# A change to a kernel

A Trainium2 kernel in raw Bass. Each change is traced through the code before it is run; then its result is given, and at the end why.

## The inputs

The reference program's inputs, by name, type and shape:

~~~text
x: float32 [8, 1024, 512]
ctx_512: float32 [8, 64, 256]
g_xattn: float32 [1]
g_ffn: float32 [1]
L0_xattn_Wq: float32 [512, 512]
L0_xattn_bq: float32 [512]
L0_xattn_Wk: float32 [256, 512]
L0_xattn_bk: float32 [512]
L0_xattn_Wv: float32 [256, 512]
L0_xattn_bv: float32 [512]
L0_xattn_Wo: float32 [512, 512]
L0_xattn_bo: float32 [512]
L0_ffn_ternary_weight: int32 [512, 512]
L0_ffn_bias: float32 [512]
L0_ffn_act_scale: float32 []
~~~

## The kernel

This version passes the check below. Parts that the changes do not touch are left out, as marked.

~~~python
from contextlib import ExitStack
import concourse.bass as bass
from concourse import mybir
P = 128
D = 512
HEADS = 16
DK = D // HEADS
B, L, KEYS, DI = 8, 1024, 64, 256
GT = 512
T = GT // P
G = B * L // GT
GPB = L // GT
C = D // P
HPC = P // DK
PAIRS = HEADS // 2
CI = DI // P
# ... lines 17 to 29 stand in the diff
I32 = mybir.dt.int32
ALU = mybir.AluOpType
# ... lines 32 to 36 left out
def has(g):
    return not isinstance(g, int) or 0 <= g < G
def build(nc, x, ctx_in, g_x, g_f, wq, bq, wk, bk, wv, bv, wo, bo, wt, bias, act_scale, out):
    x_g = x.rearrange("b (g p t) d -> (b g) p t d", g=GPB, p=P)
    out_g = out.rearrange("b (g p t) d -> (b g) p t d", g=GPB, p=P)
    with ExitStack() as ctx:
        def sb(name, shape, dt):
            return ctx.enter_context(nc.sbuf_tensor(name, shape, dt))
        def sem(name):
            return ctx.enter_context(nc.semaphore(name))
        ps_score = ctx.enter_context(nc.psum_tensor("ps_score", [P, 2, 1024], F32))
        ps_proj = ctx.enter_context(nc.psum_tensor("ps_proj", [P, 2, 512], F32))
        ps_tr = ctx.enter_context(nc.psum_tensor("ps_tr", [P, 2, 512], F32))
        x_in = sb("x_in", [P, 2, T, D], F32)
# ... lines 51 to 54 left out
        qT_hi = sb("qT_hi", [P, C, GT], F16)
        qT_lo = sb("qT_lo", [P, C, GT], F16)
        q_hilo = sb("q_hilo", [P, PAIRS, GT], F16)
        q_max = sb("q_max", [P, PAIRS, GT], F16)
        nmax = sb("nmax", [P, T, HEADS], BF16)
        nmaxT = sb("nmaxT", [HEADS, GT], F16)
        p32 = sb("p32", [P, 2, 2 * GT], F32)
# ... lines 62 to 82 left out
        wq_hi = sb("wq_hi", [P, C, D], F16)
        wq_lo = sb("wq_lo", [P, C, D], F16)
        wo_hi = sb("wo_hi", [P, C, D], F16)
        wo_lo = sb("wo_lo", [P, C, D], F16)
        wt_T = sb("wt_T", [P, C, D], BF16)
        kT_hi = sb("kT_hi", [P, C, B * KEYS], F16)
        kT_lo = sb("kT_lo", [P, C, B * KEYS], F16)
        v_all = sb("v_all", [P, B, D], F16)
        kb_hi2 = sb("kb_hi", [P, 2, PAIRS, P], F16)
        kb_lo2 = sb("kb_lo", [P, 2, PAIRS, P], F16)
        vb_hi2 = sb("vb_hi", [P, 2, PAIRS, VW], F16)
        vb_lo2 = sb("vb_lo", [P, 2, PAIRS, VW], F16)
        kb_hi, kb_lo, vb_hi, vb_lo = ([block_[:, bank, :, :] for bank in range(2)]
                                      for block_ in (kb_hi2, kb_lo2, vb_hi2, vb_lo2))
# ... lines 97 to 106 stand in the diff
        gate = sb("gate", [P, 2], F32)
        consts = sb("consts", [P, 4], F32)
        wq32 = y[:, :, :]
        wo32 = att[:, :, :]
        wk32 = pT_lo[:, 0:4, :].bitcast(F32).rearrange("p a b -> p (a b)").rearrange("p (k n) -> p k n", k=CI)
# ... lines 112 to 118 stand in the diff
        wv_hi, wv_lo = yq[:, 0:2, :].bitcast(F16), yq[:, 2:4, :].bitcast(F16)
        wtb = yqT[:, :, :, :].rearrange("p t c n -> p t (c n)")
        v2_hi, v2_lo = (res[:, 1, i:i + 2, :].bitcast(F16).rearrange("p a (m n) -> p (a m) n", m=2)
                        for i in (0, 2))
        x_loaded = [sem("x_loaded0"), sem("x_loaded1")]
        res_loaded = [sem("res_loaded0"), sem("res_loaded1")]
# ... lines 125 to 134 stand in the diff
            sem(n) for n in ("wk_hi_ready", "wk_ready", "wv_hi_ready", "wv_ready"))
        v_moved, split_seen = sem("v_moved"), sem("split_seen")
# ... lines 137 to 146 stand in the diff
            sem(n) for n in ("xn_ready", "xn_hi_ready", "xn_split", "xnT_ready"))
        q_projected, qT_hi_ready, qT_ready = (sem(n) for n in ("q_projected", "qT_hi_ready", "qT_ready"))
        kb_ready, vb_ready = sem("kb_ready"), sem("vb_ready")
        max_scored, max_ready, max_transposed, maxT_ready = (
            sem(n) for n in ("max_scored", "max_ready", "max_transposed", "maxT_ready"))
        q_placed, max_spread, queries_seen = sem("q_placed"), sem("max_spread"), sem("queries_seen")
        scored, p32_ready, p_hi_ready, p_ready, p_last_ready = (
            sem(n) for n in ("scored", "p32_ready", "p_hi_ready", "p_ready", "p_last_ready"))
        pv_done, rden_ready, att_ready = sem("pv_done"), sem("rden_ready"), sem("att_ready")
        att_transposed, attT_hi_ready, attT_ready = (
            sem(n) for n in ("att_transposed", "attT_hi_ready", "attT_ready"))
        res_biased, wo_done, x1_ready = sem("res_biased"), sem("wo_done"), sem("x1_ready")
        nmean2_done, sq2_done, ve2_done, rstd2_done, a2_done, ln2_done = (
            sem(n) for n in ("nmean2_done", "sq2_done", "ve2_done", "rstd2_done", "a2_done", "ln2_done"))
        y_ready, yq_ready = sem("y_ready"), sem("yq_ready")
# ... lines 162 to 167 stand in the diff
                    step(LOOP_START + n + 4 * it, (LOOP_START + n) // 2 + 2 * it, (LOOP_START + n) % 2,
                         (LOOP_START + n) // 2 % 2)
            for s in range(LOOP_END, LAST_STEP + 1):
# ... lines 171 to 197 stand in the diff
                    sp.sem_inc(split_seen, 1)
                    tiles = slice(2 * n, 2 * n + 2)
                    sp.dma_start(xnT[:, slot, tiles, :, :, :].rearrange("p t h c n -> p (t h c) n"),
                                 xn_hilo[:, tiles, :, :].rearrange("p t h d -> p (t h d)"),
                                 transpose=True).then_inc(xnT_ready, 16)
            def transpose_yq(g, n):
                sp.wait_ge(yq_ready, 2 * g + n + 1)
                sp.sem_inc(split_seen, 1)
# ... lines 206 to 208 left out
            def place_queries(s, n):
                sp.wait_ge(qT_ready, C * (s + 1) + 2 * n + 2)
# ... lines 211 to 226 stand in the diff
                        sp.dma_start(dst[h * KEYS:(h + 1) * KEYS, :, h * (DK + 1):h * (DK + 1) + DK],
                                     v_all[row:row + KEYS, bass.ts(b, 1), :]
                                     .rearrange("p o (a e d) -> p (o a) e d", e=2, d=DK)[:, :, h, :]).then_inc(vb_ready, 16)
            def step(s, b, slot, bank):
                if has(s + 3):
                    sp.wait_ge(xn_ready, T * (s + 2))
                    sp.dma_start(x_in[:, 1 - slot, :, :], x_g[s + 3]).then_inc(x_loaded[1 - slot], 16)
# ... lines 234 to 246 stand in the diff
                    if has(s - 1):
                        transpose_yq(s - 1, n)
                    if has(s + 1):
                        place_queries(s, n)
                if has(s - 1):
                    sp.wait_ge(out_ready, T * s)
                    sp.dma_start(out_g[s - 1], res[:, 1 - slot, :, :]).then_inc(out_stored[1 - slot], 16)
# ... lines 254 to 269 stand in the diff
            run_steps(sp, step)
            sp.wait_ge(out_stored[1], 16 * (B1 + 1))
            sp.dma_start(res[:, 1, :, :], x_g[G1]).then_inc(res_loaded[1], 16)
# ... lines 273 to 286 left out
        def _(pe):
            def split_mm(dst, pairs, k0, k1):
                for n, (lhsT, rhs) in enumerate(pairs):
                    last = pe.matmul(dst, lhsT, rhs, start=k0 and n == 0, stop=k1 and n == len(pairs) - 1)
                return last
            def project_q(g, s, slot, c, ks=range(C)):
# ... lines 293 to 298 left out
                elif has(g - 1):
                    pe.wait_ge(qT_ready, C * (g - 1) + c + 3)
# ... lines 301 to 303 left out
                for k in ks:
                    high, low = (xnT[:, slot, :, i, k, :] for i in range(2))
                    last = split_mm(ps_proj[:, c % 2, :],
                                    ((wq_hi[:, k, cs], high), (wq_hi[:, k, cs], low), (wq_lo[:, k, cs], high)),
                                    k == 0, k == C - 1)
                if ks[-1] == C - 1:
                    last.then_inc(q_projected, 1)
            def score_for_max(s, b, bank, t):
                if t >= 2:
# ... lines 313 to 319 stand in the diff
                    last = pe.matmul(ps_score[:, t % 2, p * P:(p + 1) * P], q_hilo[:, p, t * P:(t + 1) * P],
                                     kb_hi[bank][:, p, :], start=True, stop=True)
                last.then_inc(max_scored, 1)
            def transpose_max(s):
                if has(s - 1):
                    pe.wait_ge(attT_ready, T * (s - 1) + 3)
                pe.wait_ge(max_ready, T * (s + 1))
                for t in range(T):
                    last = pe.transpose(ps_tr[:, 0, 0:2 * P].bitcast(BF16)[0:HEADS, t * P:(t + 1) * P],
                                        nmax[:, t, :], identb[:, :])
                last.then_inc(max_transposed, 1)
            def score(s, bank, c):
                if c >= 2:
                    pe.wait_ge(p_hi_ready, C * s + c - 1)
                else:
                    pe.wait_ge(max_ready, T * s + c + 3)
                pe.wait_ge(max_spread, C * s + c + 1)
                for j in range(2):
                    p = 2 * c + j
                    dst = ps_score[:, c % 2, j * GT:(j + 1) * GT]
                    pe.matmul(dst, kb_hi[bank][:, p, :], q_hilo[:, p, :], start=True, stop=False)
                    last = pe.matmul(dst, kb_lo[bank][:, p, :], q_max[:, p, :], start=False, stop=True)
                last.then_inc(scored, 1)
# ... lines 343 to 392 left out
            def step(s, b, slot, bank):
# ... lines 394 to 411 left out
                for n in range(2):
                    score(s, bank, 2 * n)
                    score(s, bank, 2 * n + 1)
                    project_q(s + 1, s, 1 - slot, n + 1)
                project_q(s + 1, s, 1 - slot, C - 1)
                for t in range(T):
                    if has(s - 1):
                        feed_forward(s - 1, s, t)
                    if has(s):
# ... lines 421 to 427 stand in the diff
                    last = pe.transpose(ps_score[:, 0, k * 512 + r * P:k * 512 + (r + 1) * P],
                                        ctx32[:, r, k * P:(k + 1) * P], ident[:, :])
            last.then_inc(ctx_transposed, 1)
# ... lines 431 to 438 stand in the diff
                for k in range(CI):
                    pairs = (((wk_hi[:, k, cs], ctxT_hi[:, k, :]), (wk_hi[:, k, cs], ctxT_lo[:, k, :]),
# ... lines 441 to 488 stand in the diff
            transpose_att(G0, 2)
            transpose_att(G0, 3)
# ... lines 491 to 519 left out
        def _(act):
            def copy(dst, src, scale=1.0):
                return nc.scalar.activation(dst, src, ACT.Copy, scale=scale)
            def normalise(g, slot, t):
                if t == 0:
                    act.wait_ge(ln1_done, T * (g + 1))
                n = T * g + t - 1
                if not isinstance(n, int) or n > 0:
                    act.wait_ge(xn_split, n)
                nc.scalar.activation(xn[:, t % 2, :], x_in[:, slot, t, :], ACT.Identity, scale=rstd1[:, slot, t:t + 1],
                                     bias=nb1[:, slot, t:t + 1]).then_inc(xn_ready, 1)
            def high_xn(g, t):
                if t == 0 and has(g - 1):
                    act.wait_ge(xnT_ready, 32 * g)
                act.wait_ge(xn_ready, T * g + t + 1)
                copy(xn_hilo[:, t, 0, :], xn[:, t % 2, :]).then_inc(xn_hi_ready, 1)
# ... lines 536 to 546 stand in the diff
                    act.wait_ge(p_ready, (C - 1) * s + c - 1)
                elif has(s - 1):
# ... lines 549 to 552 left out
                nc.scalar.activation(p32[:, c % 2, :], ps_score[:, c % 2, :], ACT.Exp, scale=SM_SCALE,
                                     bias=PSCALE_LN).then_inc(p32_ready, 1)
                nc.scalar.activation(pT_hi[:, 2 * c:2 * c + 2, :].rearrange("p a n -> p (a n)"), ps_score[:, c % 2, :],
                                     ACT.Exp, scale=SM_SCALE, bias=PSCALE_LN).then_inc(p_hi_ready, 1)
# ... lines 557 to 574 left out
            def step(s, b, slot, bank):
# ... lines 576 to 600 left out
                probabilities(s, 2)
                scaled_norm2(s - 1, 1 - slot, 3)
                probabilities(s, 3)
                high_qT(s + 1, 2)
                high_qT(s + 1, 3)
# ... lines 606 to 661 stand in the diff
            high_attT(G0, 2)
            high_attT(G0, 3)
            deviation2(G0, 0, 0)
            deviation2(G0, 0, 1)
            max_rows(G1)
# ... lines 667 to 687 left out
        def _(dve):
            V = nc.vector
            links = [0]
            def link(ins):
                links[0] += 1
                ins.then_inc(chain, 1)
                dve.wait_ge(chain, links[0])
            def variance(g):
                dve.wait_ge(st1_done, T * (g + 1))
                dve.sem_inc(stats_seen, 1)
                for t in range(T):
                    V.bn_aggr(mv1[:, t, :], st1[:, t, :]).then_inc(mv1_done, 1)
                dve.wait_ge(mv1_done, T * (g + 1))
                V.tensor_scalar(ve1[:, :], mv1[:, :, 1], EPS, None, ALU.add).then_inc(ve1_done, 1)
            def stats1(b1, slot, t):
                if t == 0:
                    dve.wait_ge(x_loaded[slot], 16 * b1)
                V.bn_stats(st1[:, t, :], x_in[:, slot, t, :]).then_inc(st1_done, 1)
            def low_p_last(s):
                dve.wait_ge(p_hi_ready, C * (s + 1))
                V.tensor_tensor(pT_lo[:, PAIRS - 2:PAIRS, :].rearrange("p a n -> p (a n)"), p32[:, (C - 1) % 2, :],
                                pT_hi[:, PAIRS - 2:PAIRS, :].rearrange("p a n -> p (a n)"),
                                ALU.subtract).then_inc(p_last_ready, 1)
            def shift1(g, slot):
                dve.wait_ge(rstd1_done, g + 1)
                for t in range(T):
                    V.tensor_scalar(nb1[:, slot, t:t + 1], mv1[:, t, 0:1], rstd1[:, slot, t:t + 1], -1.0,
# ... lines 715 to 721 stand in the diff
                V.tensor_reduce(nmax[:, t, :], ps_score[:, t % 2, :].rearrange("p (h k) -> p h k", k=KEYS),
                                AX_X, ALU.max, negate=True).then_inc(max_ready, 1)
            def add_attention(g, slot, t):
                dve.wait_ge(res_biased, T * g + t + 1)
                dve.wait_ge(wo_done, T * g + t + 1)
                V.scalar_tensor_tensor(out=res[:, slot, t, :], in0=ps_proj[:, t % 2, :], scalar=consts[:, 0:1],
                                       in1=res[:, slot, t, :], op0=ALU.mult, op1=ALU.add,
                                       accum_out=sum2[:, t:t + 1]).then_inc(x1_ready, 1)
            def mean2(g, t):
                dve.wait_ge(x1_ready, T * g + t + 1)
                V.tensor_scalar(nmean2[:, t:t + 1], sum2[:, t:t + 1], -1.0 / D, None, ALU.mult).then_inc(nmean2_done, 1)
            def variance2(g, n):
                dve.wait_ge(sq2_done, T * g + 2 * n + 2)
                V.tensor_scalar(ve2[:, 2 * n:2 * n + 2], sq2[:, 2 * n:2 * n + 2], 1.0 / D, EPS,
                                ALU.mult, ALU.add).then_inc(ve2_done, 1)
            def spread_max(s, c):
                dve.wait_ge(maxT_ready, s + 1)
                V.tensor_copy(q_max[64:64 + HEADS, 2 * c:2 * c + 2, :],
                              nmaxT[:, :].unsqueeze(1).broadcast_to([HEADS, 2, GT])).then_inc(max_spread, 1)
# ... lines 741 to 771 left out
            def step(s, b, slot, bank):
# ... lines 773 to 806 left out
                low_p_last(s)
                low_qT(s + 1, 3)
                for t in range(T):
                    add_ffn(s - 1, 1 - slot, t)
                    if t == 1 and has(s + 3):
                        shift1(s + 3, 1 - slot)
# ... lines 813 to 897 stand in the diff
                    shift1(3, 1)
# ... lines 899 to 950 left out
        def _(pool):
            gp = nc.gpsimd
            def rsqrt1(g, slot):
                pool.wait_ge(ve1_done, g + 1)
                gp.tensor_tensor(rstd1[:, slot, :], ve1[:, :], half[:, :], ALU.pow).then_inc(rstd1_done, 1)
# ... lines 956 to 959 left out
            def low_xn(g, t):
                pool.wait_ge(xn_hi_ready, T * g + t + 1)
                gp.tensor_tensor(xn_hilo[:, t, 1, :], xn[:, t % 2, :], xn_hilo[:, t, 0, :],
                                 ALU.subtract).then_inc(xn_split, 1)
# ... lines 964 to 980 left out
            def step(s, b, slot, bank):
# ... lines 982 to 994 left out
                if has(s + 3):
                    rsqrt1(s + 3, 1 - slot)
# ... lines 997 to 1000 left out
                    bias_x(s, b, slot, t)
# ... lines 1002 to 1035 stand in the diff
            for t in range(T):
                low_xn(2, t)
# ... lines 1038 to 1046 stand in the diff
            clip_y(G0, 0)
            low_p(G1, 1)
# ... lines 1049 to 1064 left out
def kernel(**inputs):
# ... lines 1066 to 1069 left out
    arrays, args = {}, []
    for name in INPUTS:
# ... lines 1072 to 1078 stand in the diff
    args.append(nc.dram_tensor("out_x", (B, L, D), F32, kind="ExternalOutput").ap())
    build(nc, *args)
    r = run_bass_kernel_spmd(nc, [arrays], core_ids=[0])
    return r.results[0]["out_x"]
~~~

## The check

Each version is built for the chip and then run in the instruction-level simulator with its race detector on. The run must end, and the outputs must be finite and agree with the reference within bounds. A version can fail by a data race, a semaphore race, a deadlock, NaN or inf, wrong values, a read of memory that it has not written, or a refusal by the build. The simulator fills memory that was never written with NaN and refuses most reads of bytes that still belong to an earlier tile.

## Change 1, to the kernel above

~~~diff
--- before.py
+++ after.py
@@ -17,13 +17,16 @@
 VW = 2 * DK + 2
 WSCALE = 16.0
 PSCALE_LN = 6 * 0.6931471805599453
-SM_SCALE = float(DK) ** -0.5 / WSCALE
+SSCALE = WSCALE * WSCALE
+SM_SCALE = float(DK) ** -0.5 / SSCALE
 EPS = 1e-5
 QB = 127.0
 MAGIC = 12582912.0
 FMAX = 3.0e38
 Q_MOVES = 16 * 12
 K_MOVES = 16 * 3 * HPC
+Q_HILO_MOVES = 16 * 8
+K_HI_MOVES = 16 * 2 * HPC
 F32 = mybir.dt.float32
 F16 = mybir.dt.float16
 BF16 = mybir.dt.bfloat16
@@ -97,10 +100,9 @@
         ident = sb("ident", [P, P], F32)
         identb = sb("identb", [P, P], BF16)
         half = sb("half", [P, T], F32)
-        bq_c = sb("bq_c", [P, C], F32)
-        bk_c = sb("bk_c", [P, C], F32)
-        bq16 = sb("bq16", [P, C], F32)
-        bv_b = sb("bv_b", [P, D], F32)
+        bqk_c = sb("bqk_c", [P, 2, C], F32)
+        bqk16 = sb("bqk16", [P, 2, C], F32)
+        bv_c = sb("bv_c", [P, C], F32)
         bo_b = sb("bo_b", [P, D], F32)
         bias_b = sb("bias_b", [P, D], F32)
         sc_in = sb("sc_in", [P, 3], F32)
@@ -112,7 +114,7 @@
         wv32 = pT_lo[:, 4:8, :].bitcast(F32).rearrange("p a b -> p (a b)").rearrange("p (k n) -> p k n", k=CI)
         wt32 = pT_hi[:, :, :].bitcast(I32).rearrange("p a b -> p (a b)").rearrange("p (k n) -> p k n", k=C)
         ctx32 = p32[:, 0, :].rearrange("p (r n) -> p r n", r=C)
-        kv32 = p32[:, 1, :].rearrange("p (a n) -> p a n", a=2)
+        bv_hi, bv_lo = (p32[:, 1, i:i + 256].bitcast(F16).rearrange("p (k n) -> p k n", k=C) for i in (0, 256))
         ctxT_hi = attT_hi[:, 0:CI, :]
         ctxT_lo = attT_hi[:, CI:C, :]
         wk_hi, wk_lo = attT_lo[:, 0:2, :], attT_lo[:, 2:4, :]
@@ -125,10 +127,12 @@
         out_stored = [sem("out_stored0"), sem("out_stored1")]
         ctx_loaded, wk_loaded, wv_loaded, wq_loaded, wo_loaded, wt_loaded = (
             sem(n) for n in ("ctx_loaded", "wk_loaded", "wv_loaded", "wq_loaded", "wo_loaded", "wt_loaded"))
-        bk_loaded, bv_loaded, small_loaded = sem("bk_loaded"), sem("bv_loaded"), sem("small_loaded")
+        x0_loaded = [sem("x0_loaded0"), sem("x0_loaded1")]
+        bqk_loaded, small_loaded = sem("bqk_loaded"), sem("small_loaded")
+        kb_first, q_first = [sem("kb_first0"), sem("kb_first1")], [sem("q_first0"), sem("q_first1")]
         masks_zeroed, masks_ready, half_ready = sem("masks_zeroed"), sem("masks_ready"), sem("half_ready")
         zeroed, gates_ready, chain = sem("zeroed"), sem("gates_ready"), sem("chain")
-        bq16_ready = sem("bq16_ready")
+        bqk16_ready, bv_ready, bv_projected = sem("bqk16_ready"), sem("bv_ready"), sem("bv_projected")
         wq_hi_ready, wq_ready, wo_hi_ready, wo_ready = (
             sem(n) for n in ("wq_hi_ready", "wq_ready", "wo_hi_ready", "wo_ready"))
         wk_hi_ready, wk_ready, wv_hi_ready, wv_ready = (
@@ -137,10 +141,9 @@
         stats_seen, rounded_seen = sem("stats_seen"), sem("rounded_seen")
         ctx_transposed, ctxT_hi_ready, ctxT_ready = (
             sem(n) for n in ("ctx_transposed", "ctxT_hi_ready", "ctxT_ready"))
-        kv_projected, kv32_ready, kv_hi_ready, kv_split = (
-            sem(n) for n in ("kv_projected", "kv32_ready", "kv_hi_ready", "kv_split"))
+        kv_projected, kv_hi_ready, kv_split = (sem(n) for n in ("kv_projected", "kv_hi_ready", "kv_split"))
         wtb_ready, wt_transposed, wt_ready = (sem(n) for n in ("wtb_ready", "wt_transposed", "wt_ready"))
-        biases_ready = sem("biases_ready")
+        biases_ready, bias_ready = sem("biases_ready"), sem("bias_ready")
         st1_done, mv1_done, ve1_done, rstd1_done, ln1_done = (
             sem(n) for n in ("st1_done", "mv1_done", "ve1_done", "rstd1_done", "ln1_done"))
         xn_ready, xn_hi_ready, xn_split, xnT_ready = (
@@ -162,6 +165,8 @@
         y_rounded, yqT_ready = sem("y_rounded"), [sem("yqT_ready0"), sem("yqT_ready1")]
         x1_biased, ffn_done, out_ready = sem("x1_biased"), sem("ffn_done"), sem("out_ready")
         block = ctx.enter_context(nc.Block())
+        def kv_bank(n):
+            return ps_score[:, 1 - n % C // 2, n % 2 * 512:(n % 2 + 1) * 512]
         def run_steps(engine, step):
             with engine.Fori(0, (LOOP_END - LOOP_START) // 4) as it:
                 for n in range(4):
@@ -171,27 +176,28 @@
                 step(s, s // 2, s % 2, s // 2 % 2)
         @block.sync
         def _(sp):
+            for n in range(2):
+                sp.dma_start(x_in[:, 0, 2 * n:2 * n + 2, :], x_g[0][:, 2 * n:2 * n + 2, :]).then_inc(x0_loaded[n], 16)
             sp.dma_start(ctx32, ctx_in.rearrange("b k n -> (b k) n")
                          .rearrange("(r p) n -> p r n", p=P)).then_inc(ctx_loaded, 16)
             sp.dma_start(wk32, wk.rearrange("(k p) n -> p k n", p=P)).then_inc(wk_loaded, 16)
-            sp.dma_start(bk_c[:, :], bk).then_inc(bk_loaded, 16)
-            sp.dma_start(x_in[:, 0, :, :], x_g[0]).then_inc(x_loaded[0], 16)
-            sp.dma_start(wv32, wv.rearrange("(k p) n -> p k n", p=P)).then_inc(wv_loaded, 16)
-            sp.dma_start(bv_b[:, :], bv.rearrange("(a b) -> a b", a=1).partition_broadcast(P)).then_inc(bv_loaded, 16)
+            sp.dma_start(bqk_c[:, 0, :], bq).then_inc(bqk_loaded, 16)
+            sp.dma_start(bqk_c[:, 1, :], bk).then_inc(bqk_loaded, 16)
             sp.dma_start(wq32, wq.rearrange("(k p) n -> p k n", p=P)).then_inc(wq_loaded, 16)
             sp.dma_start(x_in[:, 1, :, :], x_g[1]).then_inc(x_loaded[1], 16)
-            for dst, src in ((bq_c[:, :], bq),
+            sp.dma_start(wv32, wv.rearrange("(k p) n -> p k n", p=P)).then_inc(wv_loaded, 16)
+            sp.dma_start(wt32, wt.rearrange("(k p) n -> p k n", p=P)).then_inc(wt_loaded, 16)
+            sp.dma_start(wo32, wo.rearrange("(k p) n -> p k n", p=P)).then_inc(wo_loaded, 16)
+            for dst, src in ((bv_c[:, :], bv),
                              (sc_in[:, 0:1], g_x.rearrange("(a b) -> a b", a=1).partition_broadcast(P)),
                              (sc_in[:, 1:2], g_f.rearrange("(a b) -> a b", a=1).partition_broadcast(P)),
                              (sc_in[:, 2:3], act_scale.partition_broadcast(P)),
                              (bo_b[:, :], bo.rearrange("(a b) -> a b", a=1).partition_broadcast(P)),
                              (bias_b[:, :], bias.rearrange("(a b) -> a b", a=1).partition_broadcast(P))):
                 sp.dma_start(dst, src).then_inc(small_loaded, 16)
-            sp.dma_start(wt32, wt.rearrange("(k p) n -> p k n", p=P)).then_inc(wt_loaded, 16)
-            sp.dma_start(wo32, wo.rearrange("(k p) n -> p k n", p=P)).then_inc(wo_loaded, 16)
             for slot in range(2):
                 sp.sem_inc(out_stored[slot], 16)
-            sp.wait_ge(zeroed, 6)
+            sp.sem_inc(x_loaded[0], 16)
             def transpose_xn(g, slot):
                 for n in range(2):
                     sp.wait_ge(xn_split, T * g + 2 * n + 2)
@@ -211,16 +217,23 @@
                 if has(s):
                     sp.sem_inc(queries_seen, 1)
                     sp.wait_ge(scored, C * s + 2 * n + 2)
-                for dst, row, src in ((q_hilo, 0, qT_hi), (q_hilo, 64, qT_lo), (q_max, 0, qT_hi)):
-                    for j in range(2):
-                        sp.dma_start(dst[row:row + 64, 4 * n + j:4 * n + j + 3:2, :],
-                                     src[64 * j:64 * j + 64, 2 * n:2 * n + 2, :]).then_inc(q_placed, 16)
+                for dst, row, src in QUERY_PARTS:
+                    move_queries(dst, row, src, n, q_placed)
+            QUERY_PARTS = ((q_hilo, 0, qT_hi), (q_hilo, 64, qT_lo), (q_max, 0, qT_hi))
+            def move_queries(dst, row, src, n, placed):
+                for j in range(2):
+                    sp.dma_start(dst[row:row + 64, 4 * n + j:4 * n + j + 3:2, :],
+                                 src[64 * j:64 * j + 64, 2 * n:2 * n + 2, :]).then_inc(placed, 16)
+            def key_parts(bank):
+                return (kb_hi[bank], 0, kT_hi), (kb_hi[bank], 64, kT_hi), (kb_lo[bank], 0, kT_lo)
             def place_keys(b, bank):
-                for dst, row, src in ((kb_hi[bank], 0, kT_hi), (kb_hi[bank], 64, kT_hi), (kb_lo[bank], 0, kT_lo)):
-                    for j in range(HPC):
-                        row_j = row + j % 2 * DK
-                        sp.dma_start(dst[row_j:row_j + DK, j // 2:PAIRS:2, j % 2 * KEYS:(j % 2 + 1) * KEYS],
-                                     src[j * DK:(j + 1) * DK, :, bass.ts(b, KEYS)]).then_inc(kb_ready, 16)
+                for dst, row, src in key_parts(bank):
+                    move_keys(dst, row, src, b, kb_ready)
+            def move_keys(dst, row, src, b, placed):
+                for j in range(HPC):
+                    row_j = row + j % 2 * DK
+                    sp.dma_start(dst[row_j:row_j + DK, j // 2:PAIRS:2, j % 2 * KEYS:(j % 2 + 1) * KEYS],
+                                 src[j * DK:(j + 1) * DK, :, bass.ts(b, KEYS)]).then_inc(placed, 16)
             def place_values(b, bank):
                 for dst, row in ((vb_hi[bank], 0), (vb_lo[bank], KEYS)):
                     for h in range(2):
@@ -234,13 +247,12 @@
                 if has(s):
                     sp.wait_ge(out_stored[slot], 16 * (b + 1))
                     sp.dma_start(res[:, slot, :, :], x_g[s]).then_inc(res_loaded[slot], 16)
-                if slot == 0 and has(s + 2):
-                    if has(s - 1):
-                        sp.wait_ge(scored, C * s)
+                if slot == 1 and has(s + 1):
+                    sp.wait_ge(scored, C * s)
                     place_keys(b + 1, 1 - bank)
-                if slot == 1 and has(s + 1):
-                    sp.wait_ge(pv_done, T * s)
-                    place_values(b + 1, 1 - bank)
+                if slot == 0 and has(s - 1):
+                    sp.wait_ge(pv_done, T * (s - 1))
+                    place_values(b, bank)
                 if has(s + 2):
                     transpose_xn(s + 2, slot)
                 for n in range(2):
@@ -254,16 +266,30 @@
             transpose_xn(0, 0)
             sp.wait_ge(xn_ready, T)
             sp.dma_start(x_in[:, 0, :, :], x_g[2]).then_inc(x_loaded[0], 16)
+            sp.wait_ge(zeroed, 6)
+            sp.wait_ge(masks_ready, 4)
             sp.wait_ge(kv_split, C)
-            place_keys(0, 0)
+            for part in key_parts(0)[0:2]:
+                move_keys(*part, 0, kb_first[0])
+            transpose_xn(1, 1)
+            for n in range(2):
+                sp.wait_ge(qT_ready, 2 * n + 2)
+                for part in QUERY_PARTS[0:2]:
+                    move_queries(*part, n, q_first[0])
+            move_keys(*key_parts(0)[2], 0, kb_first[1])
+            for n in range(2):
+                move_queries(*QUERY_PARTS[2], n, q_first[1])
             sp.wait_ge(kv_split, C + B // 2)
             for half_n in range(2):
                 for row, src in ((0, v2_hi), (KEYS, v2_lo)):
                     sp.dma_start(v_all[row:row + KEYS, half_n:B:2, :],
                                  src[half_n * KEYS:(half_n + 1) * KEYS, :, :]).then_inc(v_moved, 16)
-            transpose_xn(1, 1)
-            place_queries(-1, 0)
-            place_queries(-1, 1)
+            sp.wait_ge(kb_first[0], K_HI_MOVES)
+            sp.wait_ge(kb_first[1], K_MOVES - K_HI_MOVES)
+            sp.sem_inc(kb_ready, K_MOVES)
+            sp.wait_ge(q_first[0], Q_HILO_MOVES)
+            sp.wait_ge(q_first[1], Q_MOVES - Q_HILO_MOVES)
+            sp.sem_inc(q_placed, Q_MOVES)
             sp.wait_ge(v_moved, 64)
             place_values(0, 0)
             step(0, 0, 0, 0)
@@ -313,7 +339,7 @@
                     pe.wait_ge(max_ready, T * s + t - 1)
                 elif has(s - 1):
                     pe.wait_ge(att_ready, T * (s - 1) + t + 3)
-                if t == 0:
+                if t == 0 and has(s - 1):
                     pe.wait_ge(q_placed, Q_MOVES * (s + 1))
                     pe.wait_ge(kb_ready, K_MOVES * (b + 1))
                 for p in range(PAIRS):
@@ -421,7 +447,7 @@
                         apply_v(s, b, bank, t)
                     if has(s) and t >= 2:
                         transpose_att(s, t - 2)
-            pe.wait_ge(masks_ready, 4)
+            pe.wait_ge(masks_ready, 2)
             pe.wait_ge(ctx_loaded, 16)
             for k in range(CI):
                 for r in range(C):
@@ -431,8 +457,8 @@
             pe.wait_ge(ctxT_ready, 1)
             pe.wait_ge(wk_ready, 1)
             def project_kv(n):
-                if n >= 2:
-                    pe.wait_ge(kv32_ready, n - 1)
+                if n >= C:
+                    pe.wait_ge(kv_split, n - C + 1)
                 if n == C:
                     pe.wait_ge(wv_ready, 1)
                 cs = slice(n % C * P, (n % C + 1) * P)
@@ -441,48 +467,60 @@
                               (wk_lo[:, k, cs], ctxT_hi[:, k, :])) if n < C else
                              ((ctxT_hi[:, k, cs], wv_hi[:, k, :]), (ctxT_hi[:, k, cs], wv_lo[:, k, :]),
                               (ctxT_lo[:, k, cs], wv_hi[:, k, :])))
-                    last = split_mm(ps_score[:, 1, (n % 2) * 512:(n % 2 + 1) * 512], pairs, k == 0, k == CI - 1)
+                    last = split_mm(kv_bank(n), pairs, k == 0, k == CI - 1)
                 last.then_inc(kv_projected, 1)
-            for n in range(C + B // 2):
+            def transpose_wt(n):
+                bank = ps_tr[:, n, :].bitcast(BF16)
+                for k in (n, n + 2):
+                    for o in range(C):
+                        last = pe.transpose(bank[:, (k // 2) * D + o * P:(k // 2) * D + (o + 1) * P],
+                                            wtb[:, o, k * P:(k + 1) * P], identb[:, :])
+                last.then_inc(wt_transposed, 1)
+            def project_bv():
+                pe.wait_ge(bv_ready, 1)
+                pe.wait_ge(wo_ready, C)
+                for k in range(C):
+                    last = split_mm(ps_tr[:, 1, :], ((bv_hi[:, k, :], wo_hi[:, k, :]), (bv_hi[:, k, :], wo_lo[:, k, :]),
+                                                     (bv_lo[:, k, :], wo_hi[:, k, :])), k == 0, k == C - 1)
+                last.then_inc(bv_projected, 1)
+            for n in range(C):
                 project_kv(n)
-            def transpose_wt(k):
-                if k == 0:
-                    pe.wait_ge(wtb_ready, 1)
-                if k >= 2:
-                    pe.wait_ge(wt_ready, k - 1)
-                bank = ps_score[:, 0, (k % 2) * 512:(k % 2) * 512 + 256].bitcast(BF16)
-                for o in range(C):
-                    last = pe.transpose(bank[:, o * P:(o + 1) * P], wtb[:, o, k * P:(k + 1) * P], identb[:, :])
-                last.then_inc(wt_transposed, 1)
-            pe.wait_ge(wq_ready, C)
-            for c in range(C):
+            for k in range(C):
+                pe.wait_ge(wq_ready, k + 1)
+                project_q(0, -1, 0, 0, range(k, k + 1))
+            for c in range(1, C):
                 project_q(0, -1, 0, c)
-                if c > 0:
-                    transpose_wt(c - 1)
-            transpose_wt(C - 1)
-            pe.wait_ge(wt_ready, C)
-            pe.wait_ge(kv32_ready, C + B // 2)
-            pe.wait_ge(zeroed, 6)
+            for n in range(B // 2):
+                project_kv(C + n)
+            pe.wait_ge(wtb_ready, 1)
+            transpose_wt(0)
+            transpose_wt(1)
             project_q(1, 0, 1, 0)
+            pe.wait_ge(kv_split, C + B // 2)
+            pe.wait_ge(kb_first[0], K_HI_MOVES)
+            pe.wait_ge(q_first[0], Q_HILO_MOVES)
             score_for_max(0, 0, 0, 0)
             score_for_max(0, 0, 0, 1)
-            project_q(1, 0, 1, 1, range(0, C // 2))
+            pe.wait_ge(wt_ready, 2)
+            project_bv()
             score_for_max(0, 0, 0, 2)
             score_for_max(0, 0, 0, 3)
+            project_q(1, 0, 1, 1, range(0, C // 2))
+            transpose_max(0)
             project_q(1, 0, 1, 1, range(C // 2, C))
-            transpose_max(0)
-            project_q(1, 0, 1, 2, range(0, C // 2))
+            pe.wait_ge(q_placed, Q_MOVES)
+            pe.wait_ge(kb_ready, K_MOVES)
             score(0, 0, 0)
-            project_q(1, 0, 1, 2, range(C // 2, C))
             score(0, 0, 1)
-            for n in range(2):
-                project_q(1, 0, 1, 3, range(2 * n, 2 * n + 2))
-                score(0, 0, 2 + n)
+            project_q(1, 0, 1, 2)
+            score(0, 0, 2)
+            score(0, 0, 3)
+            project_q(1, 0, 1, 3)
+            pe.wait_ge(biases_ready, 1)
             for t in range(T):
                 apply_v(0, 0, 0, t)
                 if t >= 2:
                     transpose_att(0, t - 2)
-            pe.wait_ge(wo_ready, C)
             run_steps(pe, step)
             score_for_max(G1, B1, 1, 0)
             score_for_max(G1, B1, 1, 1)
@@ -536,11 +574,11 @@
             def high_qT(g, c):
                 act.wait_ge(q_projected, C * g + c + 1)
                 nc.scalar.activation(qT_hi[:, c, :], ps_proj[:, c % 2, :], ACT.Identity,
-                                     bias=bq16[:, c:c + 1]).then_inc(qT_hi_ready, 1)
+                                     bias=bqk16[:, 0, c:c + 1]).then_inc(qT_hi_ready, 1)
             def max_rows(s):
                 act.wait_ge(max_transposed, s + 1)
                 copy(nmaxT[0:HEADS, :], ps_tr[:, 0, 0:2 * P].bitcast(BF16)[0:HEADS, :],
-                     1.0 / 16).then_inc(maxT_ready, 1)
+                     1.0 / SSCALE).then_inc(maxT_ready, 1)
             def probabilities(s, c):
                 act.wait_ge(scored, C * s + c + 1)
                 if c >= 2:
@@ -606,56 +644,58 @@
                 for t in range(2):
                     high_attT(s, t)
             def high_kv(n):
-                act.wait_ge(kv32_ready, n + 1)
-                copy(kT_hi[:, n, :] if n < C else v2_hi[:, n - C, :], kv32[:, n % 2, :]).then_inc(kv_hi_ready, 1)
+                act.wait_ge(kv_projected, n + 1)
+                if n < C:
+                    nc.scalar.activation(kT_hi[:, n, :], kv_bank(n), ACT.Identity,
+                                         bias=bqk16[:, 1, n:n + 1]).then_inc(kv_hi_ready, 1)
+                else:
+                    copy(v2_hi[:, n - C, :], kv_bank(n)).then_inc(kv_hi_ready, 1)
+            act.wait_ge(ctx_transposed, 1)
+            copy(ctxT_hi, ps_score[:, 0, :].rearrange("p (k n) -> p k n", k=CI)).then_inc(ctxT_hi_ready, 1)
             act.wait_ge(wk_loaded, 16)
             copy(wk_hi, wk32, WSCALE).then_inc(wk_hi_ready, 1)
-            act.wait_ge(ctx_transposed, 1)
-            copy(ctxT_hi, ps_score[:, 0, :].rearrange("p (k n) -> p k n", k=CI)).then_inc(ctxT_hi_ready, 1)
-            act.wait_ge(wv_loaded, 16)
-            copy(wv_hi, wv32, WSCALE).then_inc(wv_hi_ready, 1)
-            high_kv(0)
-            high_kv(1)
-            high_kv(2)
-            act.wait_ge(wq_loaded, 16)
             for n in range(2):
                 for t in (2 * n, 2 * n + 1):
                     normalise(0, 0, t)
                     high_xn(0, t)
-                high_kv(3 + n)
-                for k in (2 * n, 2 * n + 1):
-                    copy(wq_hi[:, k, :], wq32[:, k, :], WSCALE).then_inc(wq_hi_ready, 1)
-            high_kv(5)
-            high_kv(6)
-            high_kv(7)
+            act.wait_ge(wq_loaded, 16)
+            for k in range(C):
+                copy(wq_hi[:, k, :], wq32[:, k, :], WSCALE).then_inc(wq_hi_ready, 1)
+            act.wait_ge(bqk16_ready, 1)
+            for n in range(C):
+                high_kv(n)
+            act.wait_ge(wv_loaded, 16)
+            copy(wv_hi, wv32, WSCALE).then_inc(wv_hi_ready, 1)
+            for t in range(T):
+                normalise(1, 1, t)
+                high_xn(1, t)
+                if t >= 1:
+                    high_qT(0, t - 1)
+            act.wait_ge(wo_loaded, 16)
+            for k in range(C):
+                copy(wo_hi[:, k, :], wo32[:, k, :], WSCALE).then_inc(wo_hi_ready, 1)
+            high_qT(0, C - 1)
+            for n in range(C, C + B // 2):
+                high_kv(n)
             act.wait_ge(small_loaded, 16 * 6)
             nc.scalar.activation(gate[:, :], sc_in[:, 0:2], ACT.Tanh).then_inc(gates_ready, 1)
-            act.wait_ge(bq16_ready, 1)
-            for t in range(T):
-                normalise(1, 1, t)
-                high_xn(1, t)
-            for c in range(C + 1):
-                if c < C:
-                    high_qT(0, c)
-                if c > 0:
-                    act.wait_ge(wt_transposed, c)
-                    bank = ps_score[:, 0, (c - 1) % 2 * 512:(c - 1) % 2 * 512 + 256].bitcast(BF16)
-                    copy(wt_T[:, c - 1, :], bank).then_inc(wt_ready, 1)
+            for n in range(2):
+                act.wait_ge(wt_transposed, n + 1)
+                copy(wt_T[:, n:C:2, :], ps_tr[:, n, :].bitcast(BF16).rearrange("p (m d) -> p m d", m=2)
+                     ).then_inc(wt_ready, 1)
             for t in range(T):
                 normalise(2, 0, t)
                 high_xn(2, t)
             act.wait_ge(q_placed, Q_MOVES)
             high_qT(1, 0)
-            act.wait_ge(wo_loaded, 16)
-            for k in range(C):
-                copy(wo_hi[:, k, :], wo32[:, k, :], WSCALE).then_inc(wo_hi_ready, 1)
+            max_rows(0)
             high_qT(1, 1)
-            max_rows(0)
+            probabilities(0, 0)
+            probabilities(0, 1)
             high_qT(1, 2)
-            for c in range(C - 1):
-                probabilities(0, c)
+            probabilities(0, 2)
+            probabilities(0, 3)
             high_qT(1, 3)
-            probabilities(0, C - 1)
             high_attT(0, 0)
             high_attT(0, 1)
             run_steps(act, step)
@@ -715,7 +755,7 @@
                                     ALU.mult, ALU.mult).then_inc(ln1_done, 1)
             def low_qT(g, c):
                 dve.wait_ge(qT_hi_ready, C * g + c + 1)
-                V.scalar_tensor_tensor(out=qT_lo[:, c, :], in0=ps_proj[:, c % 2, :], scalar=bq16[:, c:c + 1],
+                V.scalar_tensor_tensor(out=qT_lo[:, c, :], in0=ps_proj[:, c % 2, :], scalar=bqk16[:, 0, c:c + 1],
                                        in1=qT_hi[:, c, :], op0=ALU.add, op1=ALU.subtract).then_inc(qT_ready, 1)
             def row_max(s, t):
                 dve.wait_ge(max_scored, T * s + t + 1)
@@ -813,85 +853,82 @@
                     divide(s, t)
                     if t >= 2:
                         low_attT(s, t - 2)
-            def shifted_kv(n):
-                dve.wait_ge(kv_projected, n + 1)
-                if n >= 2:
-                    dve.wait_ge(kv_split, n - 1)
-                src = ps_score[:, 1, (n % 2) * 512:(n % 2 + 1) * 512]
+            def low_kv(n):
+                dve.wait_ge(kv_hi_ready, n + 1)
                 if n < C:
-                    V.tensor_scalar(kv32[:, n % 2, :], src, 1.0 / WSCALE, bk_c[:, n:n + 1], ALU.mult,
-                                    ALU.add).then_inc(kv32_ready, 1)
+                    V.scalar_tensor_tensor(out=kT_lo[:, n, :], in0=kv_bank(n), scalar=bqk16[:, 1, n:n + 1],
+                                           in1=kT_hi[:, n, :], op0=ALU.add, op1=ALU.subtract).then_inc(kv_split, 1)
                 else:
-                    V.scalar_tensor_tensor(out=kv32[:, n % 2, :], in0=src, scalar=1.0 / WSCALE, in1=bv_b[:, :],
-                                           op0=ALU.mult, op1=ALU.add).then_inc(kv32_ready, 1)
+                    V.tensor_tensor(v2_lo[:, n - C, :], kv_bank(n), v2_hi[:, n - C, :],
+                                    ALU.subtract).then_inc(kv_split, 1)
             def low_weight(dst, src32, src_hi):
                 return V.scalar_tensor_tensor(out=dst, in0=src32, scalar=WSCALE, in1=src_hi,
                                               op0=ALU.mult, op1=ALU.subtract)
-            dve.wait_ge(wk_hi_ready, 1)
-            low_weight(wk_lo, wk32, wk_hi).then_inc(wk_ready, 1)
+            for t in range(T):
+                dve.wait_ge(x0_loaded[t // 2], 16)
+                stats1(1, 0, t)
+            variance(0)
+            shift1(0, 0)
             dve.wait_ge(ctxT_hi_ready, 1)
             V.tensor_tensor(ctxT_lo, ps_score[:, 0, :].rearrange("p (k n) -> p k n", k=CI), ctxT_hi,
                             ALU.subtract).then_inc(ctxT_ready, 1)
-            dve.wait_ge(bk_loaded, 16)
-            stats1(1, 0, 0)
-            stats1(1, 0, 1)
-            shifted_kv(0)
-            stats1(1, 0, 2)
-            stats1(1, 0, 3)
-            shifted_kv(1)
-            variance(0)
-            shifted_kv(2)
+            dve.wait_ge(wk_hi_ready, 1)
+            low_weight(wk_lo, wk32, wk_hi).then_inc(wk_ready, 1)
+            dve.wait_ge(bqk_loaded, 32)
+            V.tensor_scalar(bqk16[:, :, :], bqk_c[:, :, :], WSCALE, None, ALU.mult).then_inc(bqk16_ready, 1)
+            for k in range(C):
+                dve.wait_ge(wq_hi_ready, k + 1)
+                low_weight(wq_lo[:, k, :], wq32[:, k, :], wq_hi[:, k, :]).then_inc(wq_ready, 1)
+            for t in range(T):
+                stats1(1, 1, t)
+            variance(1)
+            low_kv(0)
+            shift1(1, 1)
+            for n in range(1, C):
+                low_kv(n)
             dve.wait_ge(wv_hi_ready, 1)
             low_weight(wv_lo, wv32, wv_hi).then_inc(wv_ready, 1)
-            shift1(0, 0)
-            shifted_kv(3)
-            dve.wait_ge(bv_loaded, 16)
-            shifted_kv(4)
-            for k in range(C):
-                if k == 2:
-                    for t in range(3):
-                        stats1(1, 1, t)
-                    shifted_kv(5)
-                    stats1(1, 1, 3)
-                    variance(1)
-                dve.wait_ge(wq_hi_ready, k + 1)
-                low_weight(wq_lo[:, k, :], wq32[:, k, :], wq_hi[:, k, :]).then_inc(wq_ready, 1)
-            shifted_kv(6)
-            shifted_kv(7)
-            shift1(1, 1)
-            dve.wait_ge(small_loaded, 16 * 6)
-            V.tensor_scalar(bq16[:, :], bq_c[:, :], WSCALE, None, ALU.mult).then_inc(bq16_ready, 1)
+            low_qT(0, 0)
             dve.wait_ge(wt_loaded, 16)
             V.tensor_scalar(wtb, wt32, -1.0, None, ALU.add).then_inc(wtb_ready, 1)
-            for c in range(C):
-                stats1(2, 0, c)
-                if c == C - 1:
-                    variance(2)
-                low_qT(0, c)
-            shift1(2, 0)
-            row_max(0, 0)
-            low_qT(1, 0)
-            for t in range(1, T):
-                row_max(0, t)
-            low_qT(1, 1)
-            for c in range(C):
-                spread_max(0, c)
-            low_qT(1, 2)
-            for t in range(T):
-                stats1(2, 1, t)
-            variance(3)
-            dve.wait_ge(gates_ready, 1)
-            link(V.tensor_scalar(consts[:, 0:1], gate[:, 0:1], 1.0 / WSCALE, None, ALU.mult))
-            link(V.tensor_scalar(consts[:, 1:2], sc_in[:, 2:3], 1e-5, FMAX, ALU.max, ALU.min))
-            link(V.reciprocal(consts[:, 2:3], consts[:, 1:2]))
-            link(V.tensor_tensor(consts[:, 3:4], gate[:, 1:2], consts[:, 1:2], ALU.mult))
-            V.tensor_scalar(bo_b[:, :], bo_b[:, :], gate[:, 0:1], None, ALU.mult).then_inc(biases_ready, 1)
-            V.tensor_scalar(bias_b[:, :], bias_b[:, :], gate[:, 1:2], None, ALU.mult).then_inc(biases_ready, 1)
+            low_qT(0, 1)
+            low_qT(0, 2)
             for k in range(C):
                 dve.wait_ge(wo_hi_ready, k + 1)
                 low_weight(wo_lo[:, k, :], wo32[:, k, :], wo_hi[:, k, :]).then_inc(wo_ready, 1)
+            low_qT(0, 3)
+            for t in range(T):
+                stats1(2, 0, t)
+            variance(2)
+            for n in range(C, C + B // 2):
+                low_kv(n)
+            shift1(2, 0)
+            dve.wait_ge(small_loaded, 16 * 6)
+            link(V.tensor_copy(bv_hi, bv_c[:, :].unsqueeze(2).broadcast_to([P, C, P])))
+            V.tensor_tensor(bv_lo, bv_c[:, :].unsqueeze(2).broadcast_to([P, C, P]), bv_hi,
+                            ALU.subtract).then_inc(bv_ready, 1)
+            dve.wait_ge(gates_ready, 1)
+            link(V.tensor_scalar(consts[:, 0:1], gate[:, 0:1], 1.0 / SSCALE, None, ALU.mult))
+            link(V.tensor_scalar(consts[:, 1:2], sc_in[:, 2:3], 1e-5, FMAX, ALU.max, ALU.min))
+            link(V.reciprocal(consts[:, 2:3], consts[:, 1:2]))
+            link(V.tensor_scalar(consts[:, 3:4], gate[:, 1:2], consts[:, 1:2], None, ALU.mult))
+            V.tensor_scalar(bias_b[:, :], bias_b[:, :], gate[:, 1:2], None, ALU.mult).then_inc(bias_ready, 1)
+            for t in range(T):
+                row_max(0, t)
+            dve.wait_ge(bv_projected, 1)
+            link(V.scalar_tensor_tensor(out=bo_b[:, :], in0=ps_tr[:, 1, :], scalar=1.0 / WSCALE, in1=bo_b[:, :],
+                                        op0=ALU.mult, op1=ALU.add))
+            V.tensor_scalar(bo_b[:, :], bo_b[:, :], gate[:, 0:1], None, ALU.mult).then_inc(biases_ready, 1)
+            for c in range(C):
+                spread_max(0, c)
+            low_qT(1, 0)
+            for t in range(T):
+                stats1(2, 1, t)
+            low_qT(1, 1)
+            variance(3)
+            low_qT(1, 2)
+            low_p_last(0)
             low_qT(1, 3)
-            low_p_last(0)
             for t in range(T):
                 divide(0, t)
                 if t == 1:
@@ -1002,34 +1039,29 @@
             gp.memset(half[:, :], -0.5).then_inc(half_ready, 1)
             gp.memset(ident[:, :], 0.0).then_inc(masks_zeroed, 1)
             gp.memset(identb[:, :], 0.0).then_inc(masks_zeroed, 1)
-            gp.memset(kb_lo2[:, :, :, :], 0.0).then_inc(masks_zeroed, 1)
+            gp.memset(kb_lo2[:, :, :, :].rearrange("p b a n -> p (b a n)").bitcast(F32), 0.0).then_inc(masks_zeroed, 1)
             pool.wait_ge(masks_zeroed, 3)
             for eye in (ident, identb):
                 gp.affine_select(out=eye[:, :], in_=eye[:, :], compare_op=ALU.not_equal, fill=1.0, base=0,
                                  pattern=[[-1, P]], channel_multiplier=1).then_inc(masks_ready, 1)
+            gp.memset(kb_hi2[:, :, :, :].rearrange("p b a n -> p (b a n)").bitcast(F32), 0.0).then_inc(zeroed, 1)
+            for block_ in (vb_lo2, vb_hi2):
+                gp.memset(block_[:, :, :, :].rearrange("p b a n -> p (b a n)").bitcast(F32), 0.0).then_inc(zeroed, 1)
+            pool.wait_ge(zeroed, 3)
+            gp.memset(vb_hi2[0:KEYS, :, :, DK:DK + 1], 1.0).then_inc(zeroed, 1)
+            gp.memset(vb_hi2[KEYS:P, :, :, 2 * DK + 1:VW], 1.0).then_inc(zeroed, 1)
+            pool.wait_ge(zeroed, 5)
+            pool.wait_ge(half_ready, 1)
+            rsqrt1(0, 0)
             for bank in range(2):
                 selector = kb_lo[bank].rearrange("p a (h k) -> p a h k", h=2)
-                gp.affine_select(out=selector, in_=selector, compare_op=ALU.not_equal, fill=16.0, base=-64,
+                gp.affine_select(out=selector, in_=selector, compare_op=ALU.not_equal, fill=SSCALE, base=-64,
                                  pattern=[[-2, PAIRS], [-1, 2], [0, KEYS]],
                                  channel_multiplier=1).then_inc(masks_ready, 1)
-            gp.memset(q_max[:, :, :], 0.0).then_inc(zeroed, 1)
-            for block_ in (kb_hi2, vb_lo2, vb_hi2):
-                gp.memset(block_[:, :, :, :], 0.0).then_inc(zeroed, 1)
-            pool.wait_ge(zeroed, 4)
-            gp.memset(vb_hi2[0:KEYS, :, :, DK:DK + 1], 1.0).then_inc(zeroed, 1)
-            gp.memset(vb_hi2[KEYS:P, :, :, 2 * DK + 1:VW], 1.0).then_inc(zeroed, 1)
-            pool.wait_ge(zeroed, 6)
-            pool.wait_ge(half_ready, 1)
-            for n in range(C + B // 2):
-                pool.wait_ge(kv_hi_ready, n + 1)
-                dst, high = (kT_lo[:, n, :], kT_hi[:, n, :]) if n < C else (v2_lo[:, n - C, :], v2_hi[:, n - C, :])
-                gp.tensor_tensor(dst, kv32[:, n % 2, :], high, ALU.subtract).then_inc(kv_split, 1)
-                if n == 1:
-                    rsqrt1(0, 0)
-                if 2 <= n < 6:
-                    low_xn(0, n - 2)
-                if n == 5:
-                    rsqrt1(1, 1)
+            for t in range(T):
+                low_xn(0, t)
+            gp.memset(q_max[:, :, :].rearrange("p a n -> p (a n)").bitcast(F32), 0.0).then_inc(zeroed, 1)
+            rsqrt1(1, 1)
             for t in range(T):
                 low_xn(1, t)
             rsqrt1(2, 0)
@@ -1038,9 +1070,10 @@
             for c in range(C - 1):
                 low_p(0, c)
             rsqrt1(3, 1)
-            pool.wait_ge(biases_ready, 2)
+            pool.wait_ge(biases_ready, 1)
             for t in range(T):
                 bias_x(0, 0, 0, t)
+            pool.wait_ge(bias_ready, 1)
             run_steps(pool, step)
             rsqrt2(G0, 0)
             low_p(G1, 0)
@@ -1072,7 +1105,7 @@
         a = np.ascontiguousarray(inputs[name])
         if a.ndim == 0:
             a = a.reshape(1, 1)
-        if name in ("L0_xattn_bq", "L0_xattn_bk"):
+        if name in ("L0_xattn_bq", "L0_xattn_bk", "L0_xattn_bv"):
             a = np.ascontiguousarray(a.reshape(C, P).T)
         arrays[f"in_{name}"] = a
         args.append(nc.dram_tensor(f"in_{name}", a.shape, mybir.dt.from_np(a.dtype), kind="ExternalInput").ap())
~~~

### Trace

1. The diff, hunk by hunk.
- Constants: `SSCALE` = 256, `Q_HILO_MOVES` = 128, `K_HI_MOVES` = 128.
- Buffers: `bqk_c`, `bqk16` and `bv_c` replace `bq_c`, `bk_c`, `bq16` and the 2 KiB `bv_b`. `bv_hi`/`bv_lo` alias p32 bank 1 in place of `kv32`.
- Semaphores: `x0_loaded`, `kb_first`, `q_first`, `bv_ready`, `bv_projected`, `bias_ready` are new. `kv32_ready` goes.
- `kv_bank(n)` spreads k/v over four PSUM banks.
- SP: load order, a split first x load, moves split into parts, `place_keys` at slot 1, `place_values` at slot 0.
- PE: new prologue, `transpose_wt` into ps_tr, `project_bv`.
- ACT, DVE, Pool: reordered prologues. K bias is added at evacuation, low parts move to DVE, memsets go through F32 views.
- Host: bv is reshaped to [P, C].

2. Scaling. k is now 16k + 16·bk and q is 16q, so scores are 256 times too large. `SM_SCALE` divides by `SSCALE`. `max_rows` scales by 1/256 and the selector fill is 256, so the subtracted maximum returns to score scale. v is kept at 16v and wo at 16wo; `consts[:, 0:1]` is gate/256. The v bias is folded: softmax rows sum to 1, so bv@wo joins bo. `bv_hi[:, k, :]` repeats bv[k·128+p] over 128 columns, every output row is 16·bv@wo, and `scalar=1.0 / WSCALE` restores it before the gate multiply. The values agree.

3. k/v banks. n=0,1 use ps_score[:, 1]; n=2,3 use ps_score[:, 0], which held the context transposes. Can project_kv(2) overwrite them too soon? PE has waited `ctxT_ready` 1, whose DVE read itself follows `ctxT_hi_ready`. For n=4, `kv_split` ≥ 1 means low_kv(0) has read bank n=0; n=7 needs 4. ACT and DVE never share a bank unordered, because low_kv waits `kv_hi_ready`.

4. DVE reading its own `bqk16` as a scalar. The Trainium skill's VectorE page says a same-engine read after write needs a semaphore. low_kv(0) waits `kv_hi_ready` 1, and ACT's high_kv(0) follows `act.wait_ge(bqk16_ready, 1)`, so the write's completion comes first. bv_hi to bv_lo and the two bo_b steps use `link`.

5. First group. x0 halves are waited by `x0_loaded[t // 2]`. `x_loaded[0]` gets 16 by sem_inc and 16 from x_g[2], so stats1(2,0) waiting 32 needs both. That DMA follows `xn_ready` 4, which chains through ln1_done to the completed statistics. Pool reaches rsqrt1(0,0) after only its own waits, so shift1(0,0) runs. normalise(0,0,2) needs xn_split 1; Pool's selectors precede low_xn(0) and wait on nothing foreign.

6. Could the middle of the prologue lock?
- DVE's wq_lo needs wq_hi, which ACT makes after high_xn(0,3); of the low parts that needs only low_xn(0,0) and low_xn(0,1).
- ACT then takes high_kv 0..3 and wv_hi; DVE takes low_kv(0), shift1(1,1), low_kv 1..3, wv_lo, low_qT(0,0). normalise(1,1,0) needs ln1_done 8, from shift1(1,1), reached after high_kv(0) alone.
- high_xn(1,0) needs xnT_ready 32, which transpose_xn(0,0) supplies early in SP order.
- project_q(0, c=2) and c=3 reuse ps_proj; their waits are at lines left out. qT_ready 1 and 2 arrive without them, since low_qT(0,0) and (0,1) precede wo_lo on DVE.
- wo_lo follows ACT's wo_hi, and high_qT(0,3) and low_qT(0,3) follow that. No cycle.

7. SP prologue. `zeroed` reaches 1+2+2+1 = 6 and `masks_ready` 4 without needing SP. kb_first[0] counts 2 parts × 4 moves × 16 = 128; q_first[0] counts 2 n × 2 parts × 2 × 16 = 128; each remainder is 64. Then kb_ready and q_placed each rise by 192, only after both shares are awaited. The removed PE wait on zeroed 6 is covered: SP waits zeroed 6 and masks_ready 4 before the first move, and PE waits on those moves. score_for_max(0) reads only kb_hi and q_hilo, exactly the first parts. score(0) reads kb_lo and q_max after q_placed and kb_ready 192.

8. ps_tr. transpose_wt(n) writes columns (k//2)·512 + o·128 of a 1024-element bf16 bank: k = n, n+2 fill 0..1023, 2 KiB exactly. ACT's copy to `wt_T[:, n:C:2, :]` matches k = n, n+2. project_bv overwrites bank 1 after wt_ready 2. Its DVE read must precede later use of that bank: `pe.wait_ge(biases_ready, 1)` stands before apply_v and transpose_att. transpose_max(0) uses bank 0, free after the same wt_ready 2.

9. p32 bank 1. 256 floats become 512 f16, viewed [4, 128], at 0 and 256. Does probabilities(0,1) overwrite bv under project_bv? It waits scored 2, incremented by PE matmuls issued later; the Trainium skill's TensorE page states matmuls complete in program order. PE also could not pass `max_spread`, which follows DVE's `bv_projected` wait.

10. Late prologue.
- PE's second score_for_max pair waits project_bv, which waits bv_ready and wo_ready. DVE issues both before row_max, and gates_ready comes from ACT after high_kv 4..7.
- spread_max needs max_rows(0): ACT reaches it after high_qT(1,0), whose q_projected 5 is ready.
- project_q(1,2) wants low_qT(1,0), which follows spread_max; score(0,0) and (0,1) need only max_spread 2. probabilities(0,2) needs low_p(0,0), and Pool has finished low_xn(2).
- stats1(2,1) needs x_g[3], issued in SP step 0 after xn_ready 8.
- low_p_last(0) precedes low_qT(1,3), as ACT puts probabilities(0,3) before high_qT(1,3). All advance.

11. Steady moves of keys. At s=1 SP waits scored 4 and fills bank 1 for b=1; PE first wants it in score_for_max(2), which also needs queries issued later in that same SP step. At s=13 it fills b=7. A wait on kb_ready 192 was passed before scored 4, so later increments cannot satisfy it.

12. Steady moves of values. At s=2 SP waits pv_done 4 and fills b=1; at s=4 it waits 12, after apply_v(2), and fills bank 0, last used at s=1. At s=14 it fills b=7. apply_v(s) is served by the same step number, after waits concerning s−2, so no loop forms. The vb_ready wait itself is in lines left out.

13. transpose_xn(2,0) in step 0 overwrites xnT slot 0. SP has waited qT_ready 4, which implies all of project_q(0) ended. v2 in res slot 1 is moved before v_moved 64, ahead of step 1's res load.

14. Legality. F32 views: 2·8·128 and 2·8·66 f16 are even counts. DVE's new operations take at most one PSUM tensor each. Pool touches only SBUF. bias_x's body is left out; the split into biases_ready and bias_ready suits bo_b now and bias_b later.

15. No fault is found on the printed lines. The riskiest new access is project_bv into ps_tr bank 1 from p32, closed by `pe.wait_ge(wt_ready, 2)` before it and `pe.wait_ge(biases_ready, 1)` after it. The forecast is a pass, with the remaining doubt in the lines left out.

Verdict before the run: it passes the check (chance of passing: 81 in 100).

### Result

The version passed the check. It also gave the right result on a Trainium2 chip.

## Why change 1 passed

A near version failed with a data race:

~~~text
RaceCondition: Serialization hazard (Pool instruction with Q7 core 0 writing SBUF partitions 64-79 then Pool instruction with Q7 core 4 writing SBUF partitions 64-79): the earlier instruction is Pool instruction #16 and engine Pool is only synchronized with Pool instructions through #14 when the current instruction issues; two Q7 cores both reading, or both writing, the same 16 SBUF partitions at the same time can corrupt data and hang the Pool engine (seen on trn2 hardware). Make the Pool engine wait for the earlier instruction's completion before it issues the current one.
Earlier instruction:
[cut]
~~~

From that version to this one:

~~~diff
--- before.py
+++ after.py
@@ -1051,4 +1051,5 @@
             gp.memset(vb_hi2[0:KEYS, :, :, DK:DK + 1], 1.0).then_inc(zeroed, 1)
             gp.memset(vb_hi2[KEYS:P, :, :, 2 * DK + 1:VW], 1.0).then_inc(zeroed, 1)
+            pool.wait_ge(zeroed, 5)
             pool.wait_ge(half_ready, 1)
             rsqrt1(0, 0)
~~~

The place that the near version breaks is the reordered Pool prologue. `gp.memset(vb_hi2[KEYS:P, :, :, 2 * DK + 1:VW], 1.0)` starts at partition 64, so Q7 core 0 writes partitions 64-79. Soon after, `rsqrt1(0, 0)` writes rstd1 from partition 0, where core 4 has partitions 64-79. The Trainium skill's GPSIMD page states that consecutive Pool instructions do not synchronise the cores; the message adds that two cores writing the same 16 partitions can corrupt data and hang the engine.

The old prologue had `pool.wait_ge(zeroed, 6)` after these memsets. The change removes it and puts `pool.wait_ge(zeroed, 5)` before `rsqrt1(0, 0)`. The value is exact: kb_hi2 gives one increment, vb_lo2 and vb_hi2 two, the ones memsets two; the q_max memset, the sixth, is issued later. So 5 means both ones memsets are complete.

The near version lacks only that line. Its remaining waits, `half_ready` and `ve1_done`, do not cover the memset, and its message names core 0 writing 64-79, then core 4 writing 64-79. The listings of both instructions are cut from the message, but of the memsets that the added wait covers only the KEYS:P memset starts at partition 64, and `rsqrt1(0, 0)` is the next Pool compute instruction after it.

The trace in hindsight. No step examined the deciding hazard. Step 7 counts `zeroed` to 6 only for the waits of SP and PE, and step 5 says "Pool reaches rsqrt1(0,0) after only its own waits" without asking why `pool.wait_ge(zeroed, 5)` stands there. The riskiest access named in step 15, `project_bv`, is not where the near version broke.

Step 10 is false in "score(0,0) and (0,1) need only max_spread 2": `score` also waits `max_ready` 3 and 4, and `q_placed` and `kb_ready` 192 stand before it. All are met, so no lock follows.

Step 7 is false in "without needing SP": the selectors follow `rsqrt1(0, 0)`, which waits `ve1_done`, and the q_max memset follows `low_xn(0, t)`, so both counts need the x_g[0] loads that SP issues. SP issues them before it waits on `zeroed` and `masks_ready`, so no lock follows there either.

Steps 6, 12 and 14 lean on left-out lines (ps_proj waits, the vb_ready wait, `bias_x`). The pass settles these doubts for the check, and the chip run gave the right result.

To carry over. When Pool work is reordered, pair each instruction whose operand starts at partition 64 with the next ones starting at 0, and check that a wait on the earlier one's completion stands between them.
